# A change to a kernel

A Trainium2 kernel in raw Bass. Each change is traced through the code before it is run; then its result is given, and at the end why.

## The inputs

From the reference program:

~~~python
kernel_name = 'mk_conv_seq_d2_conv_nhwc64_r4_99efa2'
~~~

The reference program's inputs, by name, type and shape:

~~~text
x: float32 [4, 64, 64, 16]
L0_conv_g1: float32 [16]
L0_conv_b1: float32 [16]
L0_conv_g2: float32 [16]
L0_conv_b2: float32 [16]
L0_conv_w_te: float32 [16, 32]
L0_conv_b_te: float32 [32]
L0_conv_w_fc: float32 [64, 64]
L0_conv_b_fc: float32 [64]
L0_conv_w_tp: float32 [32, 16]
L0_conv_b_tp: float32 [16]
L0_conv_w_fe: float32 [16, 32]
L0_conv_b_fe: float32 [32]
L0_conv_w_dw: float32 [3, 3, 1, 32]
L0_conv_b_dw: float32 [32]
L0_conv_w_fp: float32 [32, 16]
L0_conv_b_fp: float32 [16]
L1_conv_w_hidden: float32 [16, 192]
L1_conv_w_qkv: float32 [3, 3, 192, 192]
L1_conv_w_out: float32 [64, 16]
L1_conv_ln1_scale: float32 [16]
L1_conv_ln1_bias: float32 [16]
L1_conv_ln2_scale: float32 [64]
L1_conv_ln2_bias: float32 [64]
~~~

## The kernel

This version passes the check below. Parts that the changes do not touch are left out, as marked.

~~~python
from contextlib import ExitStack
# ... lines 2 to 8 stand in the diff
P = 128
NB, S, C = 4, 64, 16
G2 = NB // 2
H0 = 32
U = S // 2 + 1
S2 = S + 2
HID = 192
CH = HID // 3
# ... lines 17 to 25 stand in the diff
NX = 4
NW = S // NX
WJ = NX + 2
KW = WJ * C + WJ
WARM = 7
FPN = 96
def columns(*sizes):
    at, place = 0, {}
    for name, n in sizes:
        place[name] = (at, at + n)
        at += n
    return place, at
FIRST, NFIRST = columns(("f1c", 2 * U), ("f1s", 2 * U), ("mask", 2 * NB), ("sign", 1))
MORE, NMORE = columns(("dre", S), ("dim", S), ("selre", S), ("selim", S), ("nselim", S), ("ev", 2 * S), ("e2", P), ("ident", P),
# ... lines 40 to 46 stand in the diff
def constants():
    first, more, taps = np.zeros((P, NFIRST)), np.zeros((P, NMORE)), np.zeros((C, NTAPC))
    def put(name, a):
# ... lines 50 to 54 left out
    th = 2 * np.pi * np.outer(n, np.arange(U)) / S
    eye2 = np.eye(2)
    put("f1c", np.einsum("ab,yu->aybu", eye2, np.cos(th)).reshape(P, 2 * U))
# ... lines 58 to 90 left out
    pr, pc = np.meshgrid(np.arange(8), np.arange(8), indexing="ij")
# ... lines 92 to 114 left out
def laid_out(i):
    w = np.zeros((P, NWTS), np.float32)
    def put(name, a, row=0, at=0):
# ... lines 118 to 144 left out
    for q in range(2):
        put("hid", i["L1_conv_w_hidden"][:, 96 * q:96 * q + 96].T, at=H0 * q)
    wq = i["L1_conv_w_qkv"].transpose(2, 1, 0, 3).reshape(2, HID // 2, TAPS * HID).transpose(1, 0, 2)
    norm2 = np.concatenate([np.broadcast_to(i["L1_conv_" + v], (P, CH)) for v in ("ln2_scale", "ln2_bias")], 1)
    return w, np.ascontiguousarray(wq), np.ascontiguousarray(norm2)
def two_blocks(nc, x, weights, wqkv, first, more, taps, ones_rows, norm2, out):
    with ExitStack() as ctx:
        def sb(name, shape, dtype=F32):
            return ctx.enter_context(nc.sbuf_tensor(name, shape, dtype))
        def sem(name):
            return ctx.enter_context(nc.semaphore(name))
# ... lines 156 to 162 stand in the diff
                if name in place:
                    lo, hi = place[name]
                    return k[0:min(rows, k.shape[0]), lo:hi]
        def vec(name, rows=P):
            n = WTS["vecs"][0] + VECS.index(name)
            return wt[0:rows, n:n + 1]
        xt = sb("xt", [P, G2, S, C])
        x1 = sb("x1", [P, G2, S, C])
        x2 = sb("x2", [P, G2, S, C])
        xc = sb("xc", [P, G2, S, C])
        sq = sb("sq", [P, G2, S, C])
        zp = sb("zp", [P, G2, S2, C])
        st = sb("st", [P, G2, 4, S])
        spec = sb("spec", [P, 2 * UV])
        f1 = spec[:, 0:UV].rearrange("p (u b c) -> p u b c", u=U, b=NB)
        hc = spec[:, UV:2 * UV]
        tr = sb("tr", [P, G2, 2, 10, S2])
        UW = S * S2
        arena = sb("arena", [P, 4 * UW])
        sp = arena[:, 0:UV]
        gl = arena[:, 2176:2176 + 4096].rearrange("p (i b n) -> p i b n", i=2, b=NB)
        ht = arena[:, 6272:6272 + 4096].rearrange("p (u n) -> p u n", u=S)
        yy = arena[:, 10368:10368 + 2048].rearrange("p (j q x) -> p j q x", j=4, q=8)
# ... lines 186 to 193 stand in the diff
        wmix2 = sb("wmix2", [P, 2 * C])
        feg = sb("feg", [C, H0])
        brep = sb("brep", [C, KW])
# ... lines 197 to 229 stand in the diff
        f1_mm, f1_dve, f1_act, f2_mm, f2_ev = map(sem, "f1_mm f1_dve f1_act f2_mm f2_ev".split())
        m1_half, m1_mm, gelu1, m2_mm, m2_ev, ht_mm, ht_ev = map(sem, "m1_half m1_mm gelu1 m2_mm m2_ev ht_mm ht_ev".split())
        i1_mm, i1_dve, i1_act, i2_mm, x1_done = map(sem, "i1_mm i1_dve i1_act i2_mm x1_done".split())
        xb_done, zp_zero, x1b_done, uw_zero = map(sem, "xb_done zp_zero x1b_done uw_zero".split())
        w_mm, w_act, w_dve = sem("w_mm"), sem("w_act"), sem("w_dve")
# ... lines 235 to 248 stand in the diff
        def planes(g):
            return sq[:, g].rearrange("p x c -> p (x c)").rearrange("p (c x) -> p c x", c=C)
        def f1_bank(j):
            return bank[(0, 1, 2, 3, 4, 0, 1, 2)[j]]
        def f1_evac(copy, j):
            g, c4 = divmod(j, 4)
            src = f1_bank(j)[:, 0:4 * 2 * U].rearrange("p (c b u) -> p c b u", c=4, b=2)
            return copy(f1[:, :, 2 * g:2 * g + 2, 4 * c4:4 * c4 + 4].rearrange("p u b c -> p c b u"), src)
        def mix_bank(n, turn):
            return bank[(4, 5, 6, 7, 0, 1)[(NB * n + turn) % 6]]
        def w_evac(copy, j):
            g, t4 = divmod(j, 4)
            src = bank[t4][0:WJ * C, :].rearrange("p (t b y) -> p t b y", t=4, b=2)
            return copy(uw[0:WJ * C, 4 * t4:4 * t4 + 4, 2 * g:2 * g + 2, 1:S + 1], src)
        def xs(h):
# ... lines 264 to 277 stand in the diff
            j, r = divmod(n, 4)
            w, b2 = divmod(j, 2)
            return w // 2, w % 2, b2, r // 2, r % 2
        def chunk_landed(engine, n):
# ... lines 282 to 293 stand in the diff
            return w // 2, slice(x0, x0 + 16)
        def unit_after(i):
            return 2 * (i // 4) + i % 4 - 2 if i >= 0 and i % 4 >= 2 else None
# ... lines 297 to 303 stand in the diff
        @block.sync
        def _(sp_):
            xin = x.rearrange("(g b) y x c -> g (b y) x c", g=G2)
            sp_.dma_start(xt[:, 0], xin[0]).then_inc(ld_x0, 16)
            sp_.dma_start(xt[:, 1], xin[1]).then_inc(ld_x1, 16)
            sp_.dma_start(km[:, :], more).then_inc(ld_more, 16)
            sp_.dma_start(wq[:, :, :, :].rearrange("p q t n -> p q (t n)"), wqkv).then_inc(ld_q, 16)
            sp_.dma_start(ln2[:, :, :].rearrange("p i c -> p (i c)"), norm2).then_inc(ld_n2, 16)
            sp_.wait_ge(wfold_ready, 1)
            for t in range(FULL):
                j, e = divmod(t, 2)
# ... lines 315 to 323 stand in the diff
                sp_.wait_ge(tr_ev, 2 * (g + 1))
# ... lines 325 to 336 stand in the diff
                sp_.wait_ge(st_dma[b // 2], 16 * PAD_STORES)
                slots = padded.rearrange("s c b n -> (s c) b n")
                for dy, (row, n) in enumerate(GROUPS):
                    dst = ui[row:row + n, 1 - b % 2].rearrange("p x t y -> p x (t y)")[:, :, at:at + w]
# ... lines 341 to 367 stand in the diff
                    sp_.wait_ge(tiled9, 8 * th + 4 * b2 + 4)
                    load_chunk(1, th, b2)
            ov = out.rearrange("(g b) y x c -> g (b y) x c", g=G2)
            for u in range(8):
                g, cols = unit_cols(u)
                sp_.wait_ge(out_add, u + 1)
                sp_.dma_start(ov[g, :, cols, :], ot[:, g, cols, :]).then_inc(out_st, 16)
            sp_.wait_ge(out_st, 16 * 8)
        @block.gpsimd
        def _(pool):
            pool.memset(eps[:, 0:1], EPS0).then_inc(ready0, 1)
            pool.memset(eps[:, 1:2], EPS1).then_inc(ready0, 1)
            pool.memset(ht[:, U:U + 8, :], 0.0).then_inc(ready0, 1)
            pool.memset(zp[:, :, 0:S2:S2 - 1, :], 0.0).then_inc(zp_zero, 1)
            pool.wait_ge(ld_first, 16)
# ... lines 383 to 389 stand in the diff
            def pool_link(ins_):
# ... lines 391 to 403 stand in the diff
                    pool.tensor_tensor(xt[:, g, xs(h)], xt[:, g, xs(h)], per_channel("b_tp"), ALU.add).then_inc(xb_done, 1)
            pool.wait_ge(m2_mm, 5)
            pool.memset(uw[0:WJ * C, :, :, 0:S2:S2 - 1], 0.0).then_inc(uw_zero, 1)
            for g in range(G2):
                for h in range(2):
                    pool.wait_ge(centred, half_no(1, g, h))
                    pool.tensor_tensor(x1[:, g, xs(h)], x1[:, g, xs(h)], per_channel("b_fp"), ALU.add).then_inc(x1b_done, 1)
            def along(i):
                return ln2[:, i:i + 1, :].broadcast_to([P, 8, CH])
            pool.wait_ge(ld_n2, 16)
            for i in range(15):
# ... lines 415 to 418 left out
                pool.tensor_tensor(y, y, v_of(i), ALU.mult).then_inc(gated, 1)
        @block.scalar
        def _(act):
# ... lines 422 to 428 left out
            def square(k, g, halves=(0, 1)):
                for h in halves:
                    act.wait_ge(centred, half_no(k, g, h))
                    act.activation(sq[:, g, xs(h)], xc[:, g, xs(h)], ACT.Square).then_inc(squared, 1)
            def deviation(k, g, halves=(0, 1)):
                for h in halves:
# ... lines 435 to 450 stand in the diff
            deviation(0, 0)
            square(0, 1)
            deviation(0, 1)
            for j in (1, 3):
                act.wait_ge(f1_mm, j + 1)
                f1_evac(act.copy, j).then_inc(f1_act, 1)
            act.wait_ge(ld_w, 16)
            act.wait_ge(ld_taps, 16)
            act.activation(feg[:, :], const("fe", C), ACT.Copy, scale=vec("g2", C)).then_inc(fe_ready, 1)
            act.activation(brep[:, :], const("onessel", C), ACT.Copy, scale=vec("b2", C)).then_inc(fe_ready, 1)
            act.wait_ge(ld_first, 16)
            act.activation(wmix2[:, :], const("tp"), ACT.Copy, scale=const("sign")).then_inc(mix_ready, 1)
            act.wait_ge(smix_done, 1)
            act.wait_ge(te_mm, 1)
            for b in range(NB):
                for s in range(2):
                    act.activation(wmix1[:, b, s, :], bank[7][:, 0:2 * H0], ACT.Copy,
                                   scale=smix[:, NB * s + b:NB * s + b + 1]).then_inc(mix_ready, 1)
            act.activation(hb[:, 0:1], bank[7][0:H0, 64:65], ACT.Identity, bias=vec("b_te", H0)).then_inc(act_chain, 1)
            act.wait_ge(act_chain, 1)
            act.activation(hb[:, 1:2], hb[:, 0:1], ACT.Copy, scale=float(S * S)).then_inc(mix_ready, 1)
            for j in (5, 7):
# ... lines 473 to 479 stand in the diff
                w = spans(n).stop - spans(n).start
                for turn, b in enumerate(QUADS):
                    act.wait_ge(m1_mm, NB * n + turn + 1)
                    if n >= 2:
                        act.wait_ge(m2_mm, n - 1)
                    act.activation(gl[:, n % 2, b, 0:w], mix_bank(n, turn)[:, 0:w], ACT.Gelu, bias=vec("b_fc")).then_inc(gelu1, 1)
            load_table(ACT.Sqrt)
            for j in (1, 2, 3):
                act.wait_ge(i1_mm, j + 1)
                act.copy(yy[:, j].rearrange("p q x -> p (q x)"), bank[j][:, :]).then_inc(i1_act, 1)
            square(1, 0)
            deviation(1, 0)
            for j in range(4):
# ... lines 493 to 495 left out
                w_evac(act.copy, j).then_inc(w_act, 1)
            for g in range(G2):
                load_table(ACT.Gelu)
                for j in range(4 * g, 4 * g + 4):
                    if j == 2:
                        load_table(ACT.Sqrt)
# ... lines 502 to 522 stand in the diff
                    for j in (4, 5):
# ... lines 524 to 542 stand in the diff
                    act.activation(stat[:, i % 2, 2, :], stat[:, i % 2, 1, :], ACT.Sqrt, bias=eps[:, 1:2], scale=1.0 / CH).then_inc(o_sd, 1)
                i = (n - 8) // 2
                if n % 2 == 0 and 0 <= i < 16:
# ... lines 546 to 564 stand in the diff
                    if i >= 1:
                        act.wait_ge(o_var, i)
                    act.activation(oq, oc[:, i % 3], ACT.Square).then_inc(o_squared, 1)
                u = unit_after((n - 9) // 2)
                if n % 2 == 1 and u is not None:
# ... lines 570 to 572 left out
                    act.copy(fin[:, 0].rearrange("p (x s y) -> p x s y", x=8, s=4),
                             bank[7][:, 0:256].rearrange("p (s x y) -> p x s y", s=4, x=8)).then_inc(pj_ev, 1)
        @block.vector
        def _(dve):
            done = [0]
            def link(ins_):
                ins_.then_inc(chain, 1)
                done[0] += 1
                dve.wait_ge(chain, done[0])
            def bc(a):
                return a.rearrange("p (x a) -> p x a", a=1).broadcast_to([P, S // 2, C])
            def centre(g, h, src):
                link(dve.tensor_reduce(out=st[:, g, 0, xs(h)], in_=src[:, g, xs(h)], axis=AX.X, op=ALU.add))
                dve.scalar_tensor_tensor(out=xc[:, g, xs(h)], in0=bc(st[:, g, 0, xs(h)]), scalar=-1.0 / C, in1=src[:, g, xs(h)],
                                         op0=ALU.mult, op1=ALU.add).then_inc(centred, 1)
            def variance(k, g):
                for h in range(2):
                    dve.wait_ge(squared, half_no(k, g, h))
                    dve.tensor_reduce(out=st[:, g, 1, xs(h)], in_=sq[:, g, xs(h)], axis=AX.X, op=ALU.add).then_inc(var_sum, 1)
            def normalise(k, g, dst):
                for h in range(2):
# ... lines 594 to 612 stand in the diff
            variance(0, 0)
            dve.wait_ge(ld_x1, 16)
            centre(1, 0, xt)
            normalise(0, 0, planes(0).rearrange("p c x -> p x c"))
            centre(1, 1, xt)
            variance(0, 1)
            normalise(0, 1, planes(1).rearrange("p c x -> p x c"))
# ... lines 620 to 636 left out
            dve.wait_ge(dw_w_mm, 1)
            dve.tensor_tensor(wdw[:, :, :, :].rearrange("p a b h -> p (a b) h"), const("dw", KW).rearrange("p (a h) -> p a h", h=H0),
                              bank[6][0:KW, 0:H0].rearrange("p (a h) -> p a h", a=1).broadcast_to([KW, 3 * NX, H0]), ALU.mult).then_inc(wdw_ready, 1)
            for g in range(G2):
                dve.wait_ge(xb_done, 2 * g + 2)
                for xh in range(2):
                    j = 2 * g + xh
                    cols = slice(32 * xh, 32 * xh + 32)
                    dve.wait_ge(i2_mm, j + 1)
                    o = dve.tensor_tensor(x1[:, g, cols, :], x1_bank(j)[:, :].rearrange("p (c x) -> p x c", c=C),
                                          xt[:, g, cols, :], ALU.add)
                    o.then_inc(x1_done, 1)
                    dve.wait_ge(x1_done, j + 1)
                    centre(g, xh, x1)
                if g == 0:
# ... lines 652 to 658 stand in the diff
                    tx = lambda a: a[:, g, 16 * t4:16 * t4 + 16, :].rearrange("p (t x) c -> p t (x c)", t=4)
                    if t4 == 0:
                        dve.wait_ge(x1b_done, 2 * g + 1)
# ... lines 662 to 664 left out
                    dve.tensor_tensor(tx(x2), bank[j][:, 0:4 * FPN].rearrange("p (t n) -> p t n", t=4)[:, :, 0:NX * C],
                                      tx(x1), ALU.add).then_inc(x2_done, 1)
# ... lines 667 to 698 stand in the diff
                    dve.wait_ge(o_sd, i + 1)
                    link(dve.reciprocal(s[:, 3, :], s[:, 2, :]))
                    o = dve.tensor_tensor(y, y, per_group(s[:, 3, :]), ALU.mult)
                    o.then_inc(o_norm, 1)
                    if i == 15:
                        dve.wait_ge(o_norm, 16)
                        for j, op in ((0, ALU.mult), (1, ALU.add)):
                            link(dve.tensor_tensor(y, y, ln2[:, j:j + 1, :].broadcast_to([P, 8, CH]), op))
                        dve.tensor_tensor(y, y, v_of(i), ALU.mult).then_inc(gated_last, 1)
                m = n - 1
                if 0 <= m < 32:
# ... lines 710 to 716 stand in the diff
                    dve.wait_ge(o_squared, i + 1)
                    dve.tensor_reduce(out=stat[:, i % 2, 1, :], in_=groups(oq), axis=AX.X, op=ALU.add).then_inc(o_var, 1)
                i = (n - 3) // 2
                if n % 2 == 1 and 0 <= i < 16:
# ... lines 721 to 723 left out
                    link(dve.tensor_reduce(out=stat[:, i % 2, 0, :], in_=groups(o_bank(i)), axis=AX.X, op=ALU.add))
                    dve.scalar_tensor_tensor(out=groups(oc[:, i % 3]), in0=per_group(stat[:, i % 2, 0, :]), scalar=-1.0 / CH, in1=groups(o_bank(i)),
                                             op0=ALU.mult, op1=ALU.add).then_inc(o_centred, 1)
                u = unit_after((n - 10) // 2)
                if n % 2 == 0 and u is not None:
                    g, cols = unit_cols(u)
                    res = lambda a: a[:, g, cols, :].rearrange("p (h x) c -> p x h c", h=2)
                    dve.wait_ge(pj_ev, u + 1)
                    link(dve.transpose(fin[:, 1], fin[:, 0]))
                    dve.tensor_tensor(res(ot), fin[:, 1].rearrange("p (x h c) -> p x h c", x=8, h=2), res(x2), ALU.add).then_inc(out_add, 1)
        @block.tensor
        def _(pe):
            mm = pe.matmul
            def keep_warm(times, a, free=6, cols=512):
                for _ in range(times):
                    mm(bank[free][:, 0:cols], a[:, 0:P], a[:, 0:cols], start=True, stop=True)
            pe.wait_ge(ready0, 3)
# ... lines 741 to 745 left out
            mm(bank[7][0:H0, 64:65], const("te", C), vec("b1", C), start=True, stop=True).then_inc(te_mm, 1)
# ... lines 747 to 752 left out
            def conv_weights():
# ... lines 754 to 759 left out
                for q in range(2):
                    last = mm(bank[5][0:32, 0:HID], hid[:, q, :], wq[:, q, FULL, :], start=(q == 0), stop=(q == 1))
                last.then_inc(wc_mm, 1)
            pe.wait_ge(ld_first, 16)
            for j in range(8):
# ... lines 765 to 774 left out
                for c in range(4):
                    for r, name in enumerate(("f1c", "f1s")):
                        last = mm(f1_bank(j)[64 * r:64 * r + 64, 2 * U * c:2 * U * (c + 1)], planes(g)[:, 4 * c4 + c, :], const(name),
# ... lines 778 to 782 left out
            for n in range(5):
                for u in range(8 * n, min(8 * n + 8, U)):
                    for r, name in enumerate(("dre", "dim")):
                        last = mm(bank[n][64 * r:64 * r + 64, S * (u % 8):S * (u % 8) + S],
                                  f1[:, u].rearrange("p b c -> p (b c)"), const(name), start=True, stop=True)
                last.then_inc(f2_mm, 1)
            def ht_step(m):
# ... lines 790 to 792 left out
                for u in range(8 * m, min(8 * m + 8, U)):
                    for r, name in enumerate(("selre", "selim") if u < U - 1 else ("nselim", "selre")):
                        last = mm(bank[3][64 * r:64 * r + 64, S * (u % 8):S * (u % 8) + S],
                                  hc[:, S * u:S * u + S], const(name), start=True, stop=True)
                last.then_inc(ht_mm, 1)
            def mix2(n):
# ... lines 799 to 802 left out
                for b in range(NB):
                    last = mm(bank[2][H0 * b:H0 * b + H0, 0:w], wmix2[:, :], gl[:, n % 2, b, 0:w], start=True, stop=True)
# ... lines 805 to 808 left out
            def mix1(n, again):
                w = spans(n).stop - spans(n).start
                for turn, b in enumerate(QUADS):
                    r = turn // 2 if not again else 1 - turn // 2
                    rows = slice(64 * r + 32 * (b // 2), 64 * r + 32 * (b // 2) + 32)
# ... lines 814 to 816 left out
                    last = mm(mix_bank(n, turn)[:, 0:w], wmix1[rows, b].rearrange("p s n -> p (s n)"), sp[rows, spans(n)],
# ... lines 818 to 823 left out
            for turn in range(NB):
                last = mm(mix_bank(0, turn)[:, 0:1], const("fc2", H0), hb[:, 1:2], start=True, stop=True)
# ... lines 826 to 841 left out
            def inverse_x(g):
                for j in range(2 * g, 2 * g + 2):
                    for c in range(8):
                        for b2 in range(2):
                            col = C * (2 * g + b2) + 8 * (j % 2) + c
                            for part in range(2):
                                at = 64 * b2 + 32 * part
                                last = mm(bank[j][at:at + 32, S * c:S * c + S], ht[:, part:part + 32, col],
                                          const("ev")[:, S * part:S * part + S], start=True, stop=True)
                    last.then_inc(i1_mm, 1)
            def inverse_y(g):
# ... lines 853 to 856 left out
                for j in range(2 * g, 2 * g + 2):
                    cols = slice(32 * (j % 2), 32 * (j % 2) + 32)
                    src = yy[:, 2 * g:2 * g + 2, :, cols].rearrange("p j q x -> p (j q) x")
# ... lines 860 to 865 left out
            def windows(g):
                pe.wait_ge(z_done, half_no(1, g, 1))
                for t4 in range(4):
                    if g == 1:
                        pe.wait_ge(x2_done, t4 + 1)
                    for t in range(4):
                        x0 = NX * (4 * t4 + t)
                        last = pe.transpose(bank[t4][0:WJ * C, P * t:P * t + P], zp[:, g, x0:x0 + WJ, :].rearrange("p x c -> p (x c)"),
                                            const("ident"))
                    last.then_inc(w_mm, 1)
            def depthwise(j):
# ... lines 877 to 887 left out
                for dy in range(3):
                    last = mm(bank[4 + t4][:, :], wdw[:, dy].rearrange("p x h -> p (x h)"), uw[0:KW, 4 * t4:4 * t4 + 4, 2 * g:2 * g + 2, dy:dy + S],
                              start=(dy == 0), stop=(dy == 2))
                last.then_inc(dw_mm, 1)
            def project(j):
                g, t4 = divmod(j, 4)
                pe.wait_ge(gelu2, j + 1)
                if j in (2, 3):
                    pe.wait_ge(x1_done, j + 1)
                for t in range(4):
# ... lines 898 to 910 stand in the diff
            pe.wait_ge(ld_ones, 16)
            depthwise(0)
# ... lines 913 to 917 left out
            for j in range(1, 4):
                project(j)
# ... lines 920 to 981 stand in the diff
                    w, p = divmod(u, 2)
                    pe.wait_ge(yt_ev, (n - 8) // 2 + 1)
                    if u >= 1:
                        pe.wait_ge(pj_ev, u)
                    for b2 in range(2):
                        for e in range(2):
                            q = 2 * b2 + e
                            last = mm(bank[7][32 * q:32 * q + 32, 0:256], const("wo"), yt[:, 2 * b2 + p, e, :], start=True, stop=True)
                    last.then_inc(pj_mm, 1)
# ... lines 991 to 1007 left out
~~~

## The check

Each version is built for the chip and then run in the instruction-level simulator with its race detector on. The run must end, and the outputs must be finite and agree with the reference within bounds. A version can fail by a data race, a semaphore race, a deadlock, NaN or inf, wrong values, a read of memory that it has not written, or a refusal by the build. The simulator fills memory that was never written with NaN and refuses most reads of bytes that still belong to an earlier tile.

## Change 1, to the kernel above

~~~diff
--- before.py
+++ after.py
@@ -2,7 +2,7 @@
 import numpy as np
 import concourse.bass as bass
 from concourse import mybir
-F32, BF16 = mybir.dt.float32, mybir.dt.bfloat16
+F32 = mybir.dt.float32
 ACT = mybir.ActivationFunctionType
 ALU = mybir.AluOpType
 AX = mybir.AxisListType
@@ -17,9 +17,8 @@
 SL, NC = 32, 30
 TAPS = 9
 SLOTS = 8 + 2
-PAD_STORES, PART_STORES, CHUNK_LOADS = 3, 6, 2 * 3
+PAD_STORES, CHUNK_LOADS = 3, 3 + 4
 FULL = P // C
-LANES = ((2, 9, 1, 1), (9, 10, 0, 2))
 GROUPS = ((0, 3 * C), (3 * C, 3 * C), (6 * C, 2 * C))
 UV = U * S
 EPS0, EPS1 = 1e-3, 1e-6
@@ -40,7 +39,6 @@
                       ("fq", P), ("fk", P), ("inv4", CH))
 TAPC, NTAPC = columns(("rep", KW), ("onessel", KW), ("one1", KW))
 QUADS = (0, 2, 1, 3)
-SPLIT = [(d, w) for w in range(3) for d in range(3) if (d, w) != (2, 2)]
 VECS = "b_te b1 g1 b_fc g2 b2 b_dw ln1_scale ln1_bias".split()
 WTS, NWTS = columns(("teT", NB * C), ("te", H0), ("fc", 4 * H0), ("fc2", 4 * H0), ("vecs", len(VECS)), ("tp", 2 * C), ("fe", H0),
                     ("bfe", H0), ("dw", 3 * NX * H0), ("wfp", FPN), ("wo", 2 * C), ("b_tp", C), ("b_fp", C), ("hid", 2 * H0))
@@ -156,7 +154,6 @@
         psum = ctx.enter_context(nc.psum_tensor("psum", [P, 8 * 512], F32))
         bank = [psum[:, 512 * i:512 * i + 512] for i in range(8)]
         padded = nc.dram_tensor("padded", (SLOTS, C, NB, 8 * S2), F32, kind="Internal").ap()
-        parts = nc.dram_tensor("parts", (NB, 8, 3, C, 8 * S2), BF16, kind="Internal").ap()
         kf, km, kt, wt = sb("kf", [P, NFIRST]), sb("km", [P, NMORE]), sb("kt", [C, NTAPC]), sb("wt", [P, NWTS])
         def const(name, rows=P):
             for place, k in ((FIRST, kf), (MORE, km), (TAPC, kt), (WTS, wt)):
@@ -186,8 +183,7 @@
         uw = arena[:, 0:NW * NB * S2].rearrange("p (t b y) -> p t b y", t=NW, b=NB)
         gd = arena[:, 4224:4224 + NW * NB * S].rearrange("p (t b y) -> p t b y", t=NW, b=NB)
         ui = arena[:, :].rearrange("p (i z n) -> p i z n", i=2, z=2)[:, :, 0, :].rearrange("p i (x t y) -> p i x t y", x=8, t=8)
-        ui9 = arena[:, 3 * UW:4 * UW].bitcast(BF16).rearrange("p (i x t y) -> p i x t y", i=2, x=8, t=8)
-        ui9_pairs = arena[:, 3 * UW:4 * UW].rearrange("p (i x t y) -> p i x t y", i=2, x=8, t=8)
+        ui9 = arena[:, :].rearrange("p (i z n) -> p i z n", i=2, z=2)[:, :, 1, :].rearrange("p i (x t y) -> p i x t y", x=8, t=8)
         smix = sb("smix", [P, 2 * NB])
         wmix1 = sb("wmix1", [P, NB, 2, 2 * H0])
         hb = sb("hb", [H0, 2])
@@ -197,33 +193,28 @@
         wdw = sb("wdw", [KW, 3, NX, H0])
         wq = sb("wq", [HID // 2, 2, TAPS, HID])
         wfold = x2[:, 0, :, :].rearrange("p x c -> p (x c)")[:, 0:2 * HID]
-        w9 = sb("w9", [C, 2, HID])
-        w9s = sb("w9s", [C, 3, HID], BF16)
         wc = sb("wc", [P, HID])
-        wc9 = sb("wc9", [P, HID], BF16)
-        tr9 = sb("tr9", [P, 2, 3, 10, S2], BF16)
+        wc9 = sb("wc9", [P, HID])
         eps = sb("eps", [P, 2 + 10])
         tile = sb("tile", [P, 2, 4, P])
-        tile9 = sb("tile9", [P, 2, 4, P // 2])
-        tile9_bf = tile9[:, :, :, :].rearrange("p i t n -> p (i t n)").bitcast(BF16).rearrange("p (i t n) -> p i t n", i=2, t=4)
+        tile9 = sb("tile9", [P, 2, P])
         ln2 = sb("ln2", [P, 2, CH])
         stat = sb("stat", [P, 2, 4, 8])
         flat = lambda a: a[:, :, :, :].rearrange("p g x c -> p (g x c)")
-        spare = arena[:, UW:2 * UW]
-        kh = spare[:, 0:1024].rearrange("p (i q n) -> p i q n", i=2, q=2)
-        pr = spare[:, 1024:2048].rearrange("p (i q n) -> p i q n", i=2, q=2)
-        yt = spare[:, 2048:4096].rearrange("p (i e n) -> p i e n", i=4, e=2)
+        kh = spec[:, 16 * HID:16 * HID + 1024].rearrange("p (i q n) -> p i q n", i=2, q=2)
+        pr = [flat(a)[:, 8 * HID:8 * HID + 512].rearrange("p (q n) -> p q n", q=2) for a in (x1, sq)]
+        yt = sb("yt", [P, 4, 2, 256])
         oc = flat(zp)[:, 0:3 * 512].rearrange("p (i n) -> p i n", i=3)
         oq = flat(zp)[:, 3 * 512:4 * 512]
         qkv = [a.rearrange("p (e t n) -> p e t n", e=2, t=4) for a in
                (spec[:, 0:8 * HID], spec[:, 8 * HID:16 * HID], flat(sq)[:, 0:8 * HID], flat(x1)[:, 0:8 * HID])]
-        fin = flat(sq)[:, 8 * HID:8 * HID + 512].rearrange("p (i n) -> p i n", i=2)
+        fin = sb("fin", [P, 2, 256])
         ot = xt
         ld_x0, ld_x1, ld_first, ld_more, ld_taps, ld_w, ld_q, ld_ones = map(
             sem, "ld_x0 ld_x1 ld_first ld_more ld_taps ld_w ld_q ld_ones".split())
-        ready0, zero9, tr_zero = sem("ready0"), sem("zero9"), sem("tr_zero")
-        smix_done, te_mm, dw_w_mm, wc_mm, wfold_ready, w9_ready, w9_split, wc_ld = map(
-            sem, "smix_done te_mm dw_w_mm wc_mm wfold_ready w9_ready w9_split wc_ld".split())
+        ready0, tr_zero, u9_zero = sem("ready0"), sem("tr_zero"), sem("u9_zero")
+        smix_done, te_mm, dw_w_mm, wc_mm, wfold_ready, w9_ready, wc_ld = map(
+            sem, "smix_done te_mm dw_w_mm wc_mm wfold_ready w9_ready wc_ld".split())
         fe_ready, mix_ready, wdw_ready, wo_ready = map(sem, "fe_ready mix_ready wdw_ready wo_ready".split())
         chain, act_chain, pool_chain = sem("chain"), sem("act_chain"), sem("pool_chain")
         centred, squared, var_sum, sd_done, z_done = map(sem, "centred squared var_sum sd_done z_done".split())
@@ -235,14 +226,12 @@
         dw_mm, gelu2, fp_mm, x2_done = sem("dw_mm"), sem("gelu2"), sem("fp_mm"), sem("x2_done")
         tr_mm, tr_ev = sem("tr_mm"), sem("tr_ev")
         st_dma = [sem(f"st_dma{g}") for g in range(G2)]
-        st9_dma = [sem(f"st9_dma{b}") for b in range(NB)]
-        part_act, part_dve = sem("part_act"), sem("part_dve")
         im_ld = [[sem(f"im_ld{b2}{th}") for th in range(2)] for b2 in range(2)]
         tiled, qkv_mm, qkv_ev = sem("tiled"), sem("qkv_mm"), sem("qkv_ev")
         f_mm, k_ev, prod, o_mm = sem("f_mm"), sem("k_ev"), sem("prod"), sem("o_mm")
         o_centred, o_squared, o_var, o_sd, o_norm, gated = map(sem, "o_centred o_squared o_var o_sd o_norm gated".split())
         yt_mm, yt_ev, pj_mm, pj_ev, out_add, out_st = map(sem, "yt_mm yt_ev pj_mm pj_ev out_add out_st".split())
-        ld_n2, gated_last, tiled9 = sem("ld_n2"), sem("gated_last"), sem("tiled9")
+        ld_n2, gated_last, tiled9, tap9_mm = sem("ld_n2"), sem("gated_last"), sem("tiled9"), sem("tap9_mm")
         block = ctx.enter_context(nc.Block())
         def spans(n):
             return slice(512 * n, min(512 * n + 512, UV))
@@ -264,14 +253,8 @@
             return slice(S // 2 * h, S // 2 * (h + 1))
         def half_no(k, g, h):
             return 2 * (G2 * k + g) + h + 1
-        def parts_ready(b):
-            return b + 3 + 2 * (b // 2)
-        def part_of(i, b2):
-            return tr9[:, b2, i, 1:9, 1:S + 1]
-        def left_of(g, b2):
-            return xc[:, g].rearrange("p x c -> p (x c)").rearrange("p (b t y) -> p b t y", b=2, t=8)[:, b2]
         def tr_bank(g, i):
-            return bank[(0, 6)[g] + i]
+            return bank[i] if g == 0 else bank[7]
         def x1_bank(j):
             return bank[(4, 5, 2, 3)[j]]
         def where(n):
@@ -282,12 +265,9 @@
             g, th, b2, _, _ = where(n)
             if n % 4 == 0:
                 engine.wait_ge(im_ld[b2][th], 16 * CHUNK_LOADS * (g + 1))
-        def gather_into(copy, dst, src, e, n):
+        def chunk_at(n):
             g, th, b2, p, yh = where(n)
-            for h in range(2):
-                a = src[:, 1 - b2, :, 4 * th + 2 * p + h, 4 * e * yh:4 * e * yh + 4 * e].rearrange("p x (t y) -> p t x y", t=4)
-                o = copy(dst[:, n % 2, 2 * h:2 * h + 2].rearrange("p a (q x y) -> p (a q) x y", q=2, x=8), a)
-            return o
+            return 1 - b2, 4 * th + 2 * p, 32 * yh
         def unit_cols(u):
             w, p = divmod(u, 2)
             x0 = 32 * (w % 2) + 16 * p
@@ -297,7 +277,7 @@
         def v_of(i):
             return qkv[i % 4][:, :, :, 2 * CH:3 * CH].rearrange("p e t c -> p (e t) c")
         def o_bank(i):
-            return bank[4 + i % 2]
+            return bank[6]
         def gd_of(j):
             g, t4 = divmod(j, 4)
             return gd[:, 4 * t4:4 * t4 + 4, 2 * g:2 * g + 2, :]
@@ -315,9 +295,9 @@
                 dx, dy = divmod(t, 3)
                 row = GROUPS[dy][0] + C * dx
                 sp_.dma_start(wc[row:row + C, :], wfold[32 * j:32 * j + C, HID * e:HID * e + HID]).then_inc(wc_ld, 16)
-            sp_.wait_ge(w9_split, 1)
-            for r, (_, part) in enumerate(SPLIT):
-                sp_.dma_start(wc9[C * r:C * r + C, :], w9s[:, part, :]).then_inc(wc_ld, 16)
+            sp_.wait_ge(w9_ready, 1)
+            for k in range(1, 4):
+                sp_.dma_start(wc9[32 * k:32 * k + C, :], wc9[0:C, :]).then_inc(wc_ld, 16)
             sp_.wait_ge(m2_mm, 5)
             sp_.dma_start(uw[WJ * C:KW, :, :, :].rearrange("p t b y -> p (t b y)"), ones_rows).then_inc(ld_ones, 16)
             def store_padded(g):
@@ -325,12 +305,6 @@
                 for s0, s1, lane, t0 in ((1, 9, 0, 1), (0, 1, 7, 0), (9, 10, 0, 2)):
                     sp_.dma_start(padded[s0:s1, :, 2 * g:2 * g + 2, :].rearrange("s c b n -> (s c) b n"),
                                   tr[C * lane:C * (lane + s1 - s0), g, :, t0:t0 + 8, :].rearrange("p b t y -> p b (t y)")).then_inc(st_dma[g], 16)
-            def store_parts(b):
-                sp_.wait_ge(part_dve, parts_ready(b))
-                for s0, s1, lane, t0 in LANES[0:1 if b == 0 else 2]:
-                    for i in range(3):
-                        sp_.dma_start(parts[b, s0 - 2:s1 - 2, i], tr9[C * lane:C * (lane + s1 - s0), b % 2, i, t0:t0 + 8, :]
-                                      .rearrange("p t y -> p (t y)")).then_inc(st9_dma[b], 16)
             def load_taps(b, th, done):
                 t0, t1 = 4 * th, 4 * th + 4
                 at, w = S2 * t0, S2 * (t1 - t0) - 2
@@ -341,27 +315,22 @@
                     src = bass.AP(padded.tensor, slots[0:1, b, dy + at:dy + at + w].offset, [[NB * 8 * S2, n], [C * NB * 8 * S2, 8], [1, w]])
                     sp_.dma_start(dst, src).then_inc(done, 16)
             def load_last(b, th, done):
-                t0, t1 = 4 * th, 4 * th + 4
-                at, w = S2 * t0, S2 * (t1 - t0) - 2
-                sp_.wait_ge(st9_dma[b], 16 * PART_STORES)
-                rows = parts[b].rearrange("s i c n -> (i c) s n")
-                for row, n in GROUPS:
-                    dst = ui9[row:row + n, 1 - b % 2].rearrange("p x t y -> p x (t y)")
-                    sp_.dma_start(dst[:, :, at:at + w], rows[0:n, :, 2 + at:2 + at + w]).then_inc(done, 16)
+                at, w = S2 * 4 * th, 2 * S2 + 48
+                for k in range(4):
+                    a, h = divmod(k, 2)
+                    start = at + S2 * h + C * a + 2
+                    dst = ui9[32 * k:32 * k + C, 1 - b % 2].rearrange("p x t y -> p x (t y)")
+                    sp_.dma_start(dst[:, :, at:at + w], padded[2:10, :, b, start:start + w].rearrange("s c n -> c s n")).then_inc(done, 16)
             def load_chunk(g, th, b2):
                 load_taps(2 * g + b2, th, im_ld[b2][th])
                 load_last(2 * g + b2, th, im_ld[b2][th])
             store_padded(0)
-            store_parts(0)
             load_chunk(0, 0, 0)
-            store_parts(1)
             sp_.wait_ge(fp_mm, 8)
             load_chunk(0, 0, 1)
             for b2 in range(2):
                 load_chunk(0, 1, b2)
             store_padded(1)
-            for b in (2, 3):
-                store_parts(b)
             for th in range(2):
                 for b2 in range(2):
                     sp_.wait_ge(tiled, 8 * th + 4 * b2 + 4)
@@ -383,7 +352,7 @@
             pool.wait_ge(ld_w, 16)
             pool.tensor_scalar(smix[:, :], const("mask"), vec("g1"), None, ALU.mult).then_inc(smix_done, 1)
             pool.memset(tr[:, :, :, :, :], 0.0).then_inc(tr_zero, 1)
-            pool.memset(tr9[:, :, :, :, :], 0.0).then_inc(zero9, 1)
+            pool.memset(arena[:, 3 * UW:4 * UW], 0.0).then_inc(u9_zero, 1)
             def per_channel(name):
                 return const(name).rearrange("p (a c) -> p a c", a=1).broadcast_to([P, S // 2, C])
             pool_links = [0]
@@ -391,13 +360,6 @@
                 ins_.then_inc(pool_chain, 1)
                 pool_links[0] += 1
                 pool.wait_ge(pool_chain, pool_links[0])
-            def split(left, a, part, signal):
-                pool_link(pool.tensor_copy(part[0], a))
-                pool_link(pool.tensor_tensor(left, a, part[0], ALU.subtract))
-                pool_link(pool.tensor_copy(part[1], left))
-                pool.tensor_tensor(part[2], left, part[1], ALU.subtract).then_inc(signal, 1)
-            pool.wait_ge(w9_ready, 1)
-            split(w9[:, 1, :], w9[:, 0, :], [w9s[:, i, :] for i in range(3)], w9_split)
             for g in range(G2):
                 for h in range(2):
                     pool.wait_ge(centred, half_no(0, g, h))
@@ -435,16 +397,6 @@
                     act.wait_ge(var_sum, half_no(k, g, h))
                     act.activation(st[:, g, 2, xs(h)], st[:, g, 1, xs(h)], ACT.Sqrt, bias=eps[:, k // 2:k // 2 + 1],
                                    scale=1.0 / C).then_inc(sd_done, 1)
-            def part(g, i, b2):
-                if i == 0:
-                    act.wait_ge(zero9, 1)
-                    act.wait_ge(tr_ev, 2 * g + 2)
-                    if g == 1:
-                        act.wait_ge(st9_dma[b2], 16 * PART_STORES)
-                    act.copy(part_of(0, b2), tr[:, g, b2, 1:9, 1:S + 1]).then_inc(part_act, 1)
-                else:
-                    act.wait_ge(part_dve, 4 * g + b2 + 1)
-                    act.copy(part_of(1, b2), left_of(g, b2)).then_inc(part_act, 1)
             act.wait_ge(ready0, 2)
             load_table(ACT.Sqrt)
             square(0, 0)
@@ -473,7 +425,7 @@
                 act.wait_ge(f1_mm, j + 1)
                 f1_evac(act.copy, j).then_inc(f1_act, 1)
             act.wait_ge(wc_mm, 1)
-            act.copy(w9[:, 0, :], bank[5][0:C, 0:HID]).then_inc(w9_ready, 1)
+            act.copy(wc9[0:C, :], bank[5][0:C, 0:HID]).then_inc(w9_ready, 1)
             act.copy(wfold[:, :], bank[6][:, 0:2 * HID]).then_inc(wfold_ready, 1)
             load_table(ACT.Gelu)
             for n in range(5):
@@ -502,21 +454,9 @@
                         square(1, 1)
                         deviation(1, 1)
                         load_table(ACT.Gelu)
-                    if j == 6:
-                        part(0, 0, 0)
-                        part(0, 0, 1)
-                        part(0, 1, 0)
-                    if j == 7:
-                        part(0, 1, 1)
                     act.wait_ge(dw_mm, j + 1)
                     act.activation(gd_of(j), bank[4 + j % 4][:, :].rearrange("p (t b y) -> p t b y", t=4, b=2),
                                    ACT.Gelu, bias=vec("b_dw")).then_inc(gelu2, 1)
-                if g == 1:
-                    s0, s1, lane, t0 = LANES[1]
-                    act.wait_ge(part_dve, parts_ready(0))
-                    for i in range(3):
-                        act.dma_start(parts[0, s0 - 2:s1 - 2, i], tr9[C * lane:C * (lane + s1 - s0), 0, i, t0:t0 + 8, :]
-                                      .rearrange("p t y -> p (t y)")).then_inc(st9_dma[0], 16)
                 load_table(ACT.Sqrt)
                 square(2, g, (0,))
                 if g == 0:
@@ -524,19 +464,20 @@
                         act.wait_ge(w_mm, j + 1)
                         w_evac(act.copy, j).then_inc(w_act, 1)
                 square(2, g, (1,))
-                deviation(2, g)
+                if g == 0:
+                    deviation(2, 0)
             def gather9(n):
+                i, t, y0 = chunk_at(n)
                 chunk_landed(act, n)
                 if n >= 2:
                     act.wait_ge(qkv_mm, n - 1)
-                gather_into(act.copy, tile9, ui9_pairs, 4, n).then_inc(tiled9, 1)
+                act.copy(tile9[0:3 * 32 + C, n % 2].rearrange("p (q x y) -> p q x y", q=2, x=8),
+                         ui9[0:3 * 32 + C, i, :, t, y0:y0 + 16].rearrange("p x (q y) -> p q x y", q=2)).then_inc(tiled9, 1)
+            act.wait_ge(u9_zero, 1)
             gather9(0)
             for n in range(32 + 9):
                 if n + 1 < 32:
                     gather9(n + 1)
-                if n in (6, 7):
-                    for b2 in range(2):
-                        part(1, n - 6, b2)
                 i = (n - 5) // 2
                 if n % 2 == 1 and 0 <= i < 16:
                     act.wait_ge(o_var, i + 1)
@@ -546,19 +487,20 @@
                     act.wait_ge(yt_mm, i + 1)
                     if i >= 4:
                         act.wait_ge(pj_mm, unit_after(i - 2 if i % 4 < 2 else i - 4) + 1)
-                    act.copy(yt[:, i % 4].rearrange("p e n -> p (e n)"), bank[6][:, :]).then_inc(yt_ev, 1)
+                    act.copy(yt[:, i % 4].rearrange("p e n -> p (e n)"), bank[7][:, :]).then_inc(yt_ev, 1)
                 if n < 32:
                     act.wait_ge(qkv_mm, n + 1)
                     if n >= 8:
                         act.wait_ge(gated, n // 2 - 3)
-                    act.copy(qkv[n // 2 % 4][:, n % 2].rearrange("p (a t) c -> p a (t c)", a=2),
-                             psum[:, 0:1024].rearrange("p (a n) -> p a n", a=2)[:, :, 0:2 * HID]).then_inc(qkv_ev, 1)
+                    act.copy(qkv[n // 2 % 4][:, n % 2], psum[:, 0:2048].rearrange("p (t n) -> p t n", t=4)[:, :, 0:HID]).then_inc(qkv_ev, 1)
+                if n == 0:
+                    deviation(2, 1)
                 m = n - 1
                 if 0 <= m < 32:
                     act.wait_ge(f_mm, m + 1)
                     if m >= 2:
                         act.wait_ge(prod, m - 1)
-                    act.copy(kh[:, m % 2], psum[:, 1024:2048].rearrange("p (q n) -> p q n", q=2)[:, :, 256:512]).then_inc(k_ev, 1)
+                    act.copy(kh[:, m % 2], psum[:, 2048:3072].rearrange("p (q n) -> p q n", q=2)[:, :, 256:512]).then_inc(k_ev, 1)
                 i = (n - 4) // 2
                 if n % 2 == 0 and 0 <= i < 16:
                     act.wait_ge(o_centred, i + 1)
@@ -594,19 +536,10 @@
                     dve.wait_ge(sd_done, half_no(k, g, h))
                     link(dve.reciprocal(st[:, g, 3, xs(h)], st[:, g, 2, xs(h)]))
                     dve.tensor_tensor(dst[:, xs(h)], xc[:, g, xs(h)], bc(st[:, g, 3, xs(h)]), ALU.mult).then_inc(z_done, 1)
-            def split(g):
-                dve.wait_ge(tr_mm, 2 * g + 2)
-                for b2 in range(2):
-                    dve.wait_ge(part_act, 4 * g + b2 + 1)
-                    dve.tensor_tensor(left_of(g, b2), tr[:, g, b2, 1:9, 1:S + 1], part_of(0, b2), ALU.subtract).then_inc(part_dve, 1)
-                for b2 in range(2):
-                    dve.wait_ge(part_act, 4 * g + b2 + 3)
-                    dve.tensor_tensor(part_of(2, b2), left_of(g, b2), part_of(1, b2), ALU.subtract).then_inc(part_dve, 1)
-            def bordered(g):
-                for i in range(2):
-                    dve.wait_ge(tr_mm, 2 * g + i + 1)
-                    dve.tensor_scalar(tr[:, g, :, 1 + 4 * i:5 + 4 * i, 1:S + 1], tr_bank(g, i)[:, :].rearrange("p (t b y) -> p b t y", t=4, b=2),
-                                      vec("ln1_scale"), vec("ln1_bias"), ALU.mult, ALU.add).then_inc(tr_ev, 1)
+            def bordered(g, i):
+                dve.wait_ge(tr_mm, 2 * g + i + 1)
+                dve.tensor_scalar(tr[:, g, :, 1 + 4 * i:5 + 4 * i, 1:S + 1], tr_bank(g, i)[:, :].rearrange("p (t b y) -> p b t y", t=4, b=2),
+                                  vec("ln1_scale"), vec("ln1_bias"), ALU.mult, ALU.add).then_inc(tr_ev, 1)
             dve.wait_ge(ld_x0, 16)
             for h in range(2):
                 centre(0, h, xt)
@@ -652,7 +585,7 @@
                     dve.wait_ge(zp_zero, 1)
                 variance(1, g)
                 normalise(1, g, zp[:, g, 1:S + 1])
-            dve.wait_ge(wc_ld, 16 * (FULL + len(SPLIT)))
+            dve.wait_ge(wc_ld, 16 * (FULL + 3))
             for g in range(G2):
                 for j in range(4 * g, 4 * g + 4):
                     t4 = j % 4
@@ -667,32 +600,38 @@
                     if j % 2 == 1:
                         dve.wait_ge(x2_done, j + 1)
                         centre(g, t4 // 2, x2)
-                variance(2, g)
-                normalise(2, g, xc[:, g])
                 if g == 0:
+                    variance(2, 0)
+                    normalise(2, 0, xc[:, 0])
                     for j in (6, 7):
                         dve.wait_ge(w_mm, j + 1)
                         w_evac(dve.tensor_copy, j).then_inc(w_dve, 1)
                     dve.wait_ge(tr_zero, 1)
-                    bordered(0)
-                    split(0)
+                    for i in range(2):
+                        bordered(0, i)
             def gather(n):
                 chunk_landed(dve, n)
                 if n >= 2:
                     dve.wait_ge(qkv_mm, n - 1)
-                gather_into(dve.tensor_copy, tile, ui, 8, n).then_inc(tiled, 1)
+                b, t, y0 = chunk_at(n)
+                for h in range(2):
+                    o = dve.tensor_copy(tile[:, n % 2, 2 * h:2 * h + 2].rearrange("p a (q x y) -> p (a q) x y", q=2, x=8),
+                                        ui[:, b, :, t + h, y0:y0 + 32].rearrange("p x (t y) -> p t x y", t=4))
+                o.then_inc(tiled, 1)
             def groups(a):
                 return a.rearrange("p (t c) -> p t c", t=8)
             def per_group(a):
                 return a.rearrange("p (t a) -> p t a", a=1).broadcast_to([P, 8, CH])
             gather(0)
             for n in range(32 + 11):
-                if n == 7:
-                    split(1)
                 if n + 1 < 32:
                     gather(n + 1)
                 if n == 0:
-                    bordered(1)
+                    variance(2, 1)
+                if n == 1:
+                    normalise(2, 1, xc[:, 1])
+                if n in (3, 5):
+                    bordered(1, (n - 3) // 2)
                 i = (n - 5) // 2
                 if n % 2 == 1 and 0 <= i < 16:
                     y, s = groups(oc[:, i % 3]), stat[:, i % 2]
@@ -710,7 +649,7 @@
                     dve.wait_ge(k_ev, m + 1)
                     if m >= 2:
                         dve.wait_ge(o_mm, m - 1)
-                    dve.tensor_tensor(pr[:, m % 2], psum[:, 1024:2048].rearrange("p (q n) -> p q n", q=2)[:, :, 0:256],
+                    dve.tensor_tensor(pr[m % 2], psum[:, 2048:3072].rearrange("p (q n) -> p q n", q=2)[:, :, 0:256],
                                       kh[:, m % 2], ALU.mult).then_inc(prod, 1)
                 i = (n - 4) // 2
                 if n % 2 == 0 and 0 <= i < 16:
@@ -898,13 +837,12 @@
                     last = mm(bank[j][:, FPN * t:FPN * (t + 1)], gd[:, 4 * t4 + t, 2 * g:2 * g + 2, :].rearrange("p b y -> p (b y)"),
                               const("wfp"), start=True, stop=True)
                 last.then_inc(fp_mm, 1)
-            def channel_major(g):
-                for i in range(2):
-                    pe.wait_ge(z_done, half_no(2, g, i))
-                    for t in range(4):
-                        x0 = 8 * (4 * i + t)
-                        last = pe.transpose(tr_bank(g, i)[:, P * t:P * t + P], xc[:, g, x0:x0 + 8, :].rearrange("p x c -> p (x c)"), const("ident"))
-                    last.then_inc(tr_mm, 1)
+            def channel_major(g, i):
+                pe.wait_ge(z_done, half_no(2, g, i))
+                for t in range(4):
+                    x0 = 8 * (4 * i + t)
+                    last = pe.transpose(tr_bank(g, i)[:, P * t:P * t + P], xc[:, g, x0:x0 + 8, :].rearrange("p x c -> p (x c)"), const("ident"))
+                last.then_inc(tr_mm, 1)
             pe.wait_ge(i1_act, 3)
             windows(0)
             pe.wait_ge(uw_zero, 1)
@@ -920,62 +858,75 @@
             windows(1)
             depthwise(4)
             depthwise(5)
-            channel_major(0)
+            for i in range(2):
+                channel_major(0, i)
             depthwise(6)
             project(4)
             depthwise(7)
             for j in range(5, 8):
                 project(j)
-            keep_warm(5, km, 2)
-            pe.wait_ge(x2_done, 8)
-            channel_major(1)
-            keep_warm(1, km, 2)
+            keep_warm(2, km, 2)
             pe.wait_ge(tr_ev, 2)
-            pe.wait_ge(wc_ld, 16 * (FULL + len(SPLIT)))
+            pe.wait_ge(wc_ld, 16 * (FULL + 3))
+            def conv_last_tap(n):
+                pe.wait_ge(tiled9, n + 1)
+                if n >= 1:
+                    pe.wait_ge(qkv_ev, n)
+                for k in range(4):
+                    rows = slice(32 * k, 32 * k + C)
+                    last = mm(bank[k][:, 0:HID], tile9[rows, n % 2, :], wc9[rows, :], start=True, stop=False)
+                last.then_inc(tap9_mm, 1)
+            conv_last_tap(0)
             for n in range(32 + 9):
                 if n < 32:
                     pe.wait_ge(tiled, n + 1)
-                    pe.wait_ge(tiled9, n + 1)
-                    if n >= 1:
-                        pe.wait_ge(qkv_ev, n)
+                    pe.wait_ge(tap9_mm, n + 1)
                     for a in range(2):
                         for h in range(2):
-                            dst = bank[a][:, HID * h:HID * h + HID]
-                            mm(dst, tile[:, n % 2, 2 * h + a, :], wc[:, :], start=True, stop=False)
-                            last = mm(dst, tile9_bf[:, n % 2, 2 * h + a, :], wc9[:, :], start=False, stop=True)
+                            last = mm(bank[2 * a + h][:, 0:HID], tile[:, n % 2, 2 * h + a, :], wc[:, :], start=False, stop=True)
                     last.then_inc(qkv_mm, 1)
                 m = n - 1
                 if 0 <= m < 32:
                     pe.wait_ge(qkv_ev, m + 1)
+                    if m == 0:
+                        pe.wait_ge(x2_done, 8)
                     if m >= 1:
                         pe.wait_ge(prod, m)
                     for part, name in enumerate(("fq", "fk")):
                         for q in range(2):
                             rows = slice(64 * q, 64 * q + 64)
-                            last = mm(bank[2 + q][:, 256 * part:256 * part + 256], const(name)[rows],
+                            last = mm(bank[4 + q][:, 256 * part:256 * part + 256], const(name)[rows],
                                       qkv[m // 2 % 4][rows, m % 2, :, CH * part:CH * part + CH], start=True, stop=True)
                     last.then_inc(f_mm, 1)
+                if n + 1 < 32:
+                    conv_last_tap(n + 1)
                 m = n - 2
                 if 0 <= m < 32:
                     i, e = divmod(m, 2)
                     pe.wait_ge(prod, m + 1)
-                    if e == 0 and i >= 2:
-                        pe.wait_ge(o_centred, i - 1)
+                    if e == 0 and i >= 1:
+                        pe.wait_ge(o_centred, i)
                     for q in range(2):
-                        last = mm(o_bank(i)[64 * q:64 * q + 64, 256 * e:256 * e + 256], const("inv4"), pr[:, m % 2, q, :], start=True, stop=True)
+                        last = mm(o_bank(i)[64 * q:64 * q + 64, 256 * e:256 * e + 256], const("inv4"), pr[m % 2][:, q, :], start=True, stop=True)
                     last.then_inc(o_mm, 1)
+                if n in (2, 4):
+                    if n == 4:
+                        pe.wait_ge(tr_ev, 3)
+                    channel_major(1, (n - 2) // 2)
                 i = (n - 7) // 2
                 if n % 2 == 1 and 0 <= i < 16:
                     if i == 0:
                         pe.wait_ge(tr_ev, 4)
                     else:
                         pe.wait_ge(yt_ev, i)
+                        if unit_after(i - 1) is not None:
+                            pe.wait_ge(pj_ev, unit_after(i - 1) + 1)
                     if i < 15:
                         pe.wait_ge(gated, i + 1)
                     else:
                         pe.wait_ge(gated_last, 1)
                     for t in range(4):
-                        last = pe.transpose(bank[6][:, P * t:P * t + P], oc[:, i % 3, P * t:P * t + P], const("ident"))
+                        last = pe.transpose(bank[7][:, P * t:P * t + P], oc[:, i % 3, P * t:P * t + P], const("ident"))
                     last.then_inc(yt_mm, 1)
                 u = unit_after((n - 8) // 2)
                 if n % 2 == 0 and u is not None:
~~~

### Trace

1. The diff, in order.
- Header: BF16, LANES, SPLIT and PART_STORES go; CHUNK_LOADS becomes 7.
- DRAM: `parts` goes.
- SBUF: `ui9` becomes fp32 over the z=1 quarters of `arena`; w9, w9s, tr9 go; wc9 becomes fp32, and tile9 shrinks and loses its bf16 view `tile9_bf`; `kh` moves to spec, `pr` to x1/sq, `yt` and `fin` get their own tensors.
- Semaphores: zero9, w9_split, st9_dma, part_* go; u9_zero and tap9_mm come.
- Helpers: tr_bank(1)=bank 7, o_bank=bank 6, `chunk_at`.
- sync: three wc9 copies, `load_last` from `padded`. gpsimd: a memset of arena[3UW:4UW].
- scalar: new gather9, four-bank evacuation, late `deviation(2, 1)`.
- vector: late variance, normalise and bordered for g=1.
- tensor: `conv_last_tap`, bank changes, late channel_major(1).

2. Space. Per partition w9 (1536), w9s (1152) and tr9 (7920) go, tile9 falls 2048 to 1024, wc9 gains 384, yt adds 8192, fin 2048. The net is −1008 bytes, so space is not a concern.

3. Does `ui9` overlay live data? UW=4224. Index 0 is 4224..8448 and index 1 is 12672..16896. Index 0 lies over `gd` (4224..8320) and a little of `ht`; its first load follows `sp_.wait_ge(fp_mm, 8)`, when every project has read gd. Index 1 lies above `yy`, which ends at 12416, so load_chunk(0,0,0) may precede that wait. `ui` uses the other two quarters.

4. Does gather9 read unwritten bytes? It reads partitions 0..111, while the DMA fills only 32k..32k+15. In index 1 the gaps are zeroed by `pool.memset(arena[:, 3 * UW:4 * UW], 0.0)`, and ACT waits `u9_zero`. In index 0 the gaps hold gd, which the Gelu writes on all 128 rows. The highest read column is 4224+7·528+6·66+48=8364, beyond gd's 8320; 8320..8383 is ht's u=32, one of the 33 planes that the base kernel fills, and u=33 upward comes from the `ht[:, U:U + 8, :]` memset. The matmuls read only rows 32k..32k+15, so stale gap values do not enter.

5. Is the pool memset ordered before the DMA into index 1? `sp_` never waits u9_zero. The path is: memset, then the later pool adds signalling xb_done and x1b_done, which DVE awaits; then x2_done, z_done, tr_mm, tr_ev, `store_padded`, st_dma, the load. The link is Pool in-order completion. The Trainium skill states that Pool's queue is strict FIFO and that each Q7 core starts an instruction after its own share of the previous one, while an instruction completes only when all eight cores are done; so x1b_done implies that the memset has landed. The skill's warning concerns a following instruction reading another core's partitions, which is not this case. It closes through x1b_done, on an indirect chain.

6. `load_last` indices. For th=1, k=3: at=264, start=264+66+16+2=348, w=180, end 528=8·66, in bounds. The reader uses 132p+32yh+0..15, at most 180. k=2a+h carries row t+h and columns y0+16a. The main gather puts the same pair in tile[2h+a], and PE sends it to bank[2a+h]. Evacuation takes t=2a+h, as before. Each chunk makes 3+4=7 increments of 16, matching 112·(g+1).

7. wc9. ACT copies bank 5 into rows 0..15 with w9_ready; sync waits, then copies to rows 32, 64, 96; PE waits 16·11. All four blocks exist before use, row 0 transitively.

8. Row tiles in one bank: the skill warns that different row tiles may collide in the same bank. The four K=16 matmuls go to banks 0..3, one each, and PE waits `tap9_mm, n + 1` before the K=128 matmuls into those banks. The next taps wait `qkv_ev, n`. Start is on the first matmul of each bank and stop on the second, so the zero regions are sound.

9. Bank entry. Banks 0 and 1 last held channel_major(0), read by bordered(0): PE waits tr_ev 2. Bank 2 has keep_warm only, after earlier evacuations. Banks 4 and 5 hold project(4), (5); PE waits x2_done 8 at m=0. Bank 6 follows at n=2. Bank 7 held project(7): channel_major(1,0) waits z_done 11, which follows DVE's x2_done 8. The second half waits tr_ev 3; yt i=0 waits tr_ev 4, and later ones wait yt_ev i and pj_ev. Single o_bank: e=0 of i≥1 waits o_centred i, sent after both DVE reads.

10. New overlays. kh is spec 3072..4095 of 4224, past qkv[1] ending at 3072. pr[0] is x1 1536..2047, past qkv[3]; pr[1] is sq 1536..2047, past qkv[2]. Does late variance(2,1), reading sq 1024..2047, meet them? DVE writes pr[1] at n=2, after n=1's sd_done wait, which depends on var_sum. ACT writes qkv[2] at n=4, after its own deviation waited var_sum. x1 is last read for x2_done 8, which DVE awaits before pr[0] and PE before f_mm. ACT's qkv[3] write at n=6 follows f_mm.

11. Deadlock, first trips. PE n=0 needs tap(0), tiled 1; it gives qkv_mm 1. ACT n=0 does gather9(1), evacuates (qkv_ev 1), then deviation(2,1), needing DVE n=0's variance after gather(1): no PE wait beyond. PE tap(1) gets tiled9 2 and qkv_ev 1. DVE n=1 normalises; PE n=2 transposes; DVE n=3 bordered gives tr_ev 3; PE n=4 proceeds; DVE n=5 gives tr_ev 4, PE n=7 needs it. sync then stores g=1, needed only at chunk 16.

12. Middle trip n=10: tap(11) needs tiled9 12 (ACT n=10, qkv_mm 10) and qkv_ev 11. ACT n=10 needs yt_mm 2 (PE n=9), gated 2 (DVE n=7's o_norm), qkv_mm 11, all earlier. o e=0, i=4 waits o_centred 4 from DVE n=9, which needs o_mm 8 from PE n=9. Last trip: n=31 skips tap(32); tails keep the same lags. No cycle appears.

13. Operands: ACT copies SBUF at partition 0; matmul K=16 at bases 0/32/64/96 is an allowed row start; DVE takes one PSUM input; GpSimd touches SBUF only.

14. Forecast: every place closes on printed lines. The riskiest new access is the DMA into ui9 index 1 behind the pool memset, closed by x1b_done and the chain to tr_ev; the row-tile change in banks 0..3 is closed by `tap9_mm`. A pass is expected.

Verdict before the run: it passes the check (chance of passing: 77 in 100).

### Result

The version passed the check. It also gave the right result on a Trainium2 chip.

## Why change 1 passed

A near version failed with a data race:

~~~text
RaceCondition: Single-core race (core 0)
WRITE(arena) without proper synchronization with prior op READ(arena) which is PE instruction #7, but this WRITE is only synchronized with PE instructions through #0.
Prior Instruction I-1493 :  PE Matmult out=[dt.float32@psum_set+3072:[[4096, 128], [1, 512]]] in=[dt.float32@arena_set+8384:[[16896, 128], [1, 512]], dt.float32@arena_set+8384:[[16896, 128], [1, 128]]] start_tensor_calc=True stop_tensor_calc=True tile_size=(128, 128) tile_position=(0, 0) 
Current Instruction I-181 :  PL Memset out=[dt.float32@arena_set+8320:[[16896, 128], [1, 128]]] mode=Const constant=0  update:S[u9_zero]++1
~~~

From that version to this one:

~~~diff
--- before.py
+++ after.py
@@ -354,5 +354,4 @@
             pool.memset(tr[:, :, :, :, :], 0.0).then_inc(tr_zero, 1)
             pool.memset(arena[:, 3 * UW:4 * UW], 0.0).then_inc(u9_zero, 1)
-            pool.memset(arena[:, 2 * UW - P:2 * UW], 0.0).then_inc(u9_zero, 1)
             def per_channel(name):
                 return const(name).rearrange("p (a c) -> p a c", a=1).broadcast_to([P, S // 2, C])
@@ -475,5 +474,5 @@
                 act.copy(tile9[0:3 * 32 + C, n % 2].rearrange("p (q x y) -> p q x y", q=2, x=8),
                          ui9[0:3 * 32 + C, i, :, t, y0:y0 + 16].rearrange("p x (q y) -> p q x y", q=2)).then_inc(tiled9, 1)
-            act.wait_ge(u9_zero, 2)
+            act.wait_ge(u9_zero, 1)
             gather9(0)
             for n in range(32 + 9):
~~~

The place that could most easily break is the gap between the four 16-row blocks of `ui9`. `gather9` copies partitions 0 to 111, but `load_last` fills only rows 32k to 32k+15.

In index 1 (arena 12672..16895) the gaps come from `pool.memset(arena[:, 3 * UW:4 * UW], 0.0)`. Every other printed arena view except `ui` ends by 12416, and `ui` uses the other quarters, so this early memset meets no earlier reader. `act.wait_ge(u9_zero, 1)` orders it before the copy.

In index 0 `gd` ends at 8320, and the highest column read is 4224+3696+396+47 = 8363. Columns 8320..8383 are `ht` plane 32, which `inverse_x` already reads. From 8384 on, `pool.memset(ht[:, U:U + 8, :], 0.0)` has written.

The near version also cleared `arena[:, 2 * UW - P:2 * UW]`, 8320..8447. The message names that Pool memset against a PE matmul reading 512 columns from 8384 into bank 6. They share 8384..8447, and no printed Pool wait covers that read. This version drops that memset and lowers the wait from 2 to 1.

The deciding rule is the message's: a write must be synchronised with a prior read on another engine.

The trace in hindsight. Step 4 decided it: it found the index 0 bytes past `gd` already written, so no second clear is needed.

Two slips. Step 4, "The highest read column is 4224+7·528+6·66+48=8364": the slice ends at 8364, and the last column read is 8363. Step 3, "a little of `ht`": index 0 spans 4224..8447, so it covers 2176 of `ht`'s 4096 columns and 2048 of `gl`; the `fp_mm` wait still covers them.

Step 4's "33 planes that the base kernel fills" rests on left-out evacuation lines, though `inverse_x` reading all 33 supports it. The runs settle step 5's indirect chain for the simulator, and the chip run gave a right result.

To carry over. When a clear is placed over a shared arena, list every view that covers those columns, including dummy warm-up matmul reads, and check that the clearing engine waits for each earlier reader; also check whether earlier writes already fill the bytes.
